# A change to a kernel

A Trainium2 kernel in raw Bass. Each change is traced through the code before it is run; then its result is given, and at the end why.

## The inputs

From the reference program:

~~~python
kernel_name = 'mk_sandwich_d1_jaxref_r4_f94bd4'
~~~

The reference program's inputs, by name, type and shape:

~~~text
L0_attn_hidden_states: float32 [4, 1024, 256]
L0_attn_Wq: float32 [256, 256]
L0_attn_Wk: float32 [256, 256]
L0_attn_Wv: float32 [256, 256]
L0_attn_Wb: float32 [4, 256]
L0_attn_conv_q: float32 [256, 4]
L0_attn_conv_k: float32 [256, 4]
L0_attn_conv_v: float32 [256, 4]
L0_attn_fir_s: float32 [4, 64, 3]
L0_attn_fir_m: float32 [4, 64, 15]
L0_attn_fir_l: float32 [4, 64, 63]
L0_attn_gate_w: float32 [4, 5, 256]
L0_attn_gate_b: float32 [4, 5]
L0_attn_log_temp: float32 [4, 1]
L0_attn_eps_param: float32 [4, 1]
L0_attn_norm_w: float32 [64]
L0_attn_Wo: float32 [256, 256]
L0_ffn_W_r: float32 [256, 256]
L0_ffn_W_k: float32 [256, 256]
L0_ffn_W_v: float32 [256, 256]
L0_ffn_mu_r: float32 [256]
L0_ffn_mu_k: float32 [256]
~~~

## The kernel

This version passes the check below. Parts that the changes do not touch are left out, as marked.

~~~python
from contextlib import ExitStack
import concourse.bass as bass
from concourse import mybir
F32 = mybir.dt.float32
ALU = mybir.AluOpType
ACT = mybir.ActivationFunctionType
AX = mybir.AxisListType.X
P = 128
B, L, D, H = 4, 1024, 256, 4
DK = D // H
C = 64
N = L // C
HALVES = D // P
PAIRS = H // 2
U = PAIRS * B
G4 = B
BLK = B * N
TAPS = 4
PAD = TAPS - 1
LP = L + PAD
NG = 6
# ... lines 22 to 27 left out
HALF = C // 2
# ... lines 29 to 31 left out
TILES = D // 4
# ... lines 33 to 35 left out
FG = D // GC
EPS, L2EPS = 1e-5, 1e-6
G_SHIFTED, G_STEPS = 5, 11
C_R, C_ID, C_UP, C_ONE = 0, 64, 192, 256
NONE = 4
NCONST = C_ONE + NONE
NSMALL = 3 * HALVES * TAPS + 2 * HALVES + 1 + PAIRS * 5 + 2 * PAIRS
def build(nc, x, out, wgate, consts, smalls, wq, wk, wv, wo, wr, wfk, wfv, fl, fms):
    ctx = ExitStack()
    with ctx:
        def sb(name, shape):
            return ctx.enter_context(nc.sbuf_tensor(name, shape, F32))
# ... lines 48 to 54 stand in the diff
        cst = sb("cst", [P, NCONST])
        ident = cst[:, C_ID:C_ID + P]
        rstack = cst[:, C_R:C_R + C]
# ... lines 58 to 64 stand in the diff
        norm_w = small[:, 28:29]
        gb = small[:, 29:39].rearrange("p (r g) -> p r g", r=PAIRS)
        inv_temp = small[:, 39:41]
        mix_eps = small[:, 41:43]
        neg_half = sb("neg_half", [P, U])
        powers = sb("powers", [P, 2, U])
        mix_scale = sb("mix_scale", [P, PAIRS])
# ... lines 72 to 77 stand in the diff
        vwin = arena[:, 0:A_V].rearrange("p (c w) -> p c w", w=BLK)
        toep = arena[:, A_V:A_V + A_T].rearrange("p (i f c t) -> p i f c t", i=2, f=NF, c=GC)
        def carve(whole, at, *shape):
            n = 1
            for k in shape:
                n *= k
            view = whole[:, at[0]:at[0] + n]
            at[0] += n
            if len(shape) == 2:
                return view.rearrange("p (a b) -> p a b", b=shape[1])
            if len(shape) == 3:
                return view.rearrange("p (a b c) -> p a b c", b=shape[1], c=shape[2])
            return view
        M_TILES = L // P
# ... lines 92 to 102 stand in the diff
        G_blk, Y_blk, Y_tok, W_u = carve(seq, sc, HALF, HALF), carve(seq, sc, HALF, HALF), carve(seq, sc, 2 * U, C), carve(seq, sc, 2 * U, C)
        G_off, Q_off = carve(seq, sc, 2 * U, HALF), carve(seq, sc, U, HALF)
        prod = carve(seq, sc, HALF * HALF // 4)
        ssel = carve(seq, sc, RING, 2, U)
        beta_at = sc[0]
        beta_T = carve(seq, sc, PAIRS, P)
        beta_blk = carve(seq, sc, GROUPS, HALF)
        d2_blk = carve(seq, sc, 1, HALF)
        sf = [0]
        fprod = carve(seq, sf, 2 * FPAIRS, 2 * ROW)
        fsum = carve(seq, sf, 2 * FPAIRS, P)
        fgate = carve(seq, sf, PAIRS, 2 * ROW)
# ... lines 115 to 118 left out
        stats_a = sb("stats_a", [P, M_TILES, 6])
        mv_a = sb("mv_a", [P, M_TILES, 2])
        ve_a = sb("ve_a", [P, M_TILES])
        rs_a = sb("rs_a", [P, M_TILES])
        cva = sb("cva", [P, 2, 256])
        ac = [0]
        def take(*shape):
            return carve(arena, ac, *shape)
        kq, atT = take(RING * U, 2, C), take(RING * U, C)
        xwin, cv, sq, G_tok = take(2 * HALVES, B, C + PAD), take(4, B, C), take(2 * U, C), take(2 * U, C)
        v_c, vp, S, rest, ut, ov, o1, o2, osq, o_n, oT, k_tok = (take(U, DK) for _ in range(12))
        x_in, t1, xn2, th, f2, t3, y_out = (take(2, D) for _ in range(7))
        rk = take(2, U)
        qs, oms, ro = (take(1, U) for _ in range(3))
        xf = take(HALVES, B, C + 1)
# ... lines 134 to 136 left out
        kq5 = kq.rearrange("p (s u) i t -> p s u i t", s=RING)
        atT4 = atT.rearrange("p (s u) t -> p s u t", s=RING)
# ... lines 139 to 147 stand in the diff
            "beta_mm", "beta_T", "beta_out", "beta_in",
            "state_zero", "window_even_in", "window_odd_in", "v_in", "x_in", *(f"{k}_{x}" for k in ("proj", "tap", "conv", "silu", "square") for x in KQ),
# ... lines 150 to 155 left out
        block = ctx.enter_context(nc.Block())
        x4 = x.rearrange("b (n t) c -> b n t c", t=C)
# ... lines 158 to 164 stand in the diff
            return n % RING
        def group_first(n):
# ... lines 167 to 174 left out
        def units(ap, k=C):
            return ap.rearrange("p (u k) -> p u k", k=k)
# ... lines 177 to 213 stand in the diff
            def window_in(m):
                if m >= N:
# ... lines 216 to 219 left out
                for hf in range(HALVES):
                    sp.dma_start(xwin4[:, m % 2, hf], xnT_dram[:, hf, :, C * m:C * m + C + PAD]).then_inc(
                        s["window_odd_in" if m % 2 else "window_even_in"], 16)
# ... lines 223 to 229 stand in the diff
                    for j in range(2):
                        sp.dma_start(x_in[HH[bb], j, :], x4[2 * j + bb, n]).then_inc(s["x_in"], 16)
            def rows_out(n):
                sp.wait_ge(s["y_out"], n + 1)
                for bb in range(2):
                    for j in range(2):
                        sp.dma_start(out4[2 * j + bb, n], y_out[HH[bb], j, :]).then_inc(s["stored"], 16)
# ... lines 237 to 241 left out
            def blocks_in(g):
# ... lines 243 to 245 left out
                for i in range(GROUP):
                    m = GROUP * g + i
                    for half in range(2):
                        for hh in range(2):
                            at_ = 32 * i + 16 * half + 8 * hh
                            first = m * P * U * C + hh * C * U * C + half * (HALF * U * C + HALF)
                            src = bass.AP(g_dram.tensor, g_dram.offset + first, [[C, U], [U * C, HALF], [1, HALF]])
                            sp.dma_start(G_blk[at_:at_ + U], src).then_inc(s["g_blk_in"], 16)
# ... lines 254 to 256 left out
            def solved_in(n):
# ... lines 258 to 263 left out
                for hh in range(2):
                    rows = slice(C * hh, C * hh + HALF)
                    src = bass.AP(g_dram.tensor, g_dram.offset + n * P * U * C + hh * C * U * C + HALF,
                                  [[U * C, HALF], [C, U], [1, HALF]])
                    sp.dma_start(G_off4[rows, n % 2], src).then_inc(landed, 16)
                    for half in range(2):
                        rows = slice(C * hh + HALF * half, C * hh + HALF * half + HALF)
                        first = g * P * HALF * HALF + (32 * i + 16 * half + 8 * hh) * HALF * HALF
                        src = bass.AP(y_dram.tensor, y_dram.offset + first, [[HALF, HALF], [HALF * HALF, U], [1, HALF]])
                        sp.dma_start(Y_tok4[rows, n % 2, :, HALF * half:HALF * half + HALF], src).then_inc(landed, 16)
            sp.wait_ge(s["beta_T"], PAIRS)
            for pr in range(PAIRS):
                for q in range(4):
                    hh, half = divmod(q, 2)
                    dst = bass.AP(beta_dram.tensor, beta_dram.offset + HALF * (16 * half + 8 * hh + G4 * pr),
                                  [[HALF, B], [HALF * P // GROUP, N], [1, HALF]])
                    sp.dma_start(dst, beta_T[0:BLK, pr, HALF * q:HALF * q + HALF]).then_inc(s["beta_out"], 16)
            sp.wait_ge(s["beta_out"], 16 * 4 * PAIRS)
# ... lines 282 to 289 stand in the diff
            values_in(0)
            rows_in(0)
            def chunk_step(n):
                m = n + LEAD
                if 0 <= n and n + 2 <= N:
                    values_in(n + 1)
                if m < N:
# ... lines 297 to 300 left out
                if 0 <= n + 2 < N and n + 2 >= 0:
# ... lines 302 to 306 left out
                if 0 <= n and n + 1 < N:
                    rows_in(n + 1)
            for n in range(-LEAD, N + 1):
                chunk_step(n)
            sp.wait_ge(s["stored"], 64 * N)
        @block.gpsimd
        def _(pool):
# ... lines 314 to 329 stand in the diff
                pool.wait_ge(s["fir_prod"], 2 * h + 2)
                if h >= FPAIRS:
# ... lines 332 to 342 left out
            def row_gate(g, n):
                return gates[:, g, :, :].rearrange("p r (b n) -> p (r b) n", n=N)[:, :, bass.ds(n, 1)]
            def norms(n):
# ... lines 346 to 348 left out
                pool.tensor_tensor(rk, ssel[:, slot_of(n)], powers[:, :, :], ALU.pow).then_inc(s["norms"], 1)
                pool.wait_ge(s["norms"], 2 * n + 1)
                pool.wait_ge(s["o1"], n)
# ... lines 352 to 364 stand in the diff
                pool.wait_ge(s["ov"], 2 * n + 1)
                ov4 = ov.rearrange("p u (d o) -> p u d o", o=1)
                pool.tensor_tensor(ov4, ov4, local, ALU.add).then_inc(s["ov"], 1)
            STEPS = HALF - 1
# ... lines 369 to 377 left out
            def solve_column(g, j):
                rows, cols = HALF - 1 - j, j + 1
                done = 2 * STEPS * g + 2 * j
# ... lines 381 to 386 left out
                if j:
                    pool.wait_ge(s["solve"], done)
                pool.tensor_tensor(part, below, above, ALU.mult).then_inc(s["solve"], 1)
                pool.wait_ge(s["solve"], done + 1)
                last = pool.tensor_tensor(into, into, part, ALU.add)
                last.then_inc(s["solve"], 1)
                if j == STEPS - 1:
                    pool.wait_ge(s["solve"], done + 2)
                    pool.nop().then_inc(s["solved"], 1)
            def power(n, src_sem, per, dst_sem, dst, src, k):
                pool.wait_ge(s[src_sem], n * per + per)
                pool.tensor_tensor(dst, src, half8 if k == U else neg_half[:, 0:k], ALU.pow).then_inc(s[dst_sem], 1)
# ... lines 399 to 418 left out
            def chunk_step(n):
# ... lines 420 to 423 left out
                if now:
                    power(n, "oms", 2, "ro", ro, oms, U)
# ... lines 426 to 438 left out
                    power(n, "st2", 3, "r2", rs[:, 1], ve[:, 1], 2)
            for n in range(-LEAD, N + 1):
# ... lines 441 to 456 stand in the diff
                act.wait_ge(s["a_vT"], b * 8 + (i - 1 if i >= 2 else 0))
                act.activation(cva[:, i % 2, :], bank[2 + i % 2][:, PAD:PAD + 256], ACT.Copy,
# ... lines 459 to 465 stand in the diff
                act.wait_ge(s["a_win"], b * 8 + i + 1)
                act.activation(vwin[:, P * (i % 2):P * (i % 2) + P, bass.ds(b * N + 4 * (i // 2), 4)],
# ... lines 468 to 508 stand in the diff
            act.wait_ge(s["beta_mm"], 1)
            for pr in range(PAIRS):
                act.activation(beta_T[0:BLK, pr, :], bank[6 + pr][0:BLK, 2 * ROW:2 * ROW + P], ACT.Copy).then_inc(s["beta_T"], 1)
            for m in range(TILES // 4):
                act.wait_ge(s["fir_turn"], 4 * m + 4)
                act.activation(fir[:, 8 * (m % 8):8 * (m % 8) + 8, m // 8, :],
                               bank[4 + m % 2][:, :].rearrange("p (d w) -> p d w", w=BLK), ACT.Copy).then_inc(s["fir_out"], 1)
            act.wait_ge(s["fir_mm"], TILES)
            def tap(m, t):
                act.wait_ge(s["proj_" + KQ[t]], m + 1)
                act.wait_ge(s["silu_" + KQ[t]], m)
                act.activation(cv[:, t], bank[t % 2][:, 0:B * (C + PAD)].rearrange("p (b t) -> p b t", b=B)[:, :, PAD:],
                               ACT.Copy, scale=conv_w[:, 1 - t // 2, t % 2, PAD:PAD + 1]).then_inc(s["tap_" + KQ[t]], 1)
            def silu(m, t):
                kind, g = t // 2, t % 2
# ... lines 524 to 526 left out
                act.activation(kq5[:, slot_of(m), grp(g), kind, :], cv[:, t], ACT.Silu).then_inc(s["silu_" + KQ[t]], 1)
            def square(m, t):
                kind, g = t // 2, t % 2
                act.wait_ge(s["silu_" + KQ[t]], m + 1)
                act.wait_ge(s["sumsq_" + "kq"[kind]], m)
                act.activation(sq[:, U * kind + G4 * g:U * kind + G4 * g + G4, :], kq5[:, slot_of(m), grp(g), kind, :],
                               ACT.Square).then_inc(s["square_" + KQ[t]], 1)
            def gram_out(m, g):
# ... lines 535 to 538 left out
                act.activation(G_tok4[:, m % 2, grp(g), :], units(bank[2][:, :], P)[:, :, 0:C], ACT.Copy).then_inc(s[f"g_tok_{g}"], 1)
            def ktok_out(n):
                act.wait_ge(s["ktr"], n + 1)
                act.wait_ge(s["state"], n)
                act.activation(k_tok, units(bank[0][:, :]), ACT.Copy).then_inc(s["ktok"], 1)
            def off_out(n):
                act.wait_ge(s["off_a"], n + 1)
                act.wait_ge(s["off_b"], n)
                act.activation(Q_off, bank[3][:, 0:U * HALF].rearrange("p (u k) -> p u k", k=HALF), ACT.Copy).then_inc(s["q_off"], 1)
            def u_out(n):
                act.wait_ge(s["umm"], n * 1 + 1)
                act.activation(ut, units(bank[4][:, :]), ACT.Copy).then_inc(s["ut"], 1)
            def state_out(n):
                act.wait_ge(s["state"], n * 1 + 1)
                act.wait_ge(s["omm"], n * 1 + 1)
                act.activation(S, units(bank[7][:, :]), ACT.Copy).then_inc(s["S"], 1)
# ... lines 555 to 557 left out
            def oT_out(n):
                act.wait_ge(s["oT_mm"], n * 1 + 1)
                act.activation(oT, units(bank[4][:, :]), ACT.Copy, scale=norm_w[:, 0:1]).then_inc(s["oT"], 1)
            def xf_out(n):
                act.wait_ge(s["xT"], n * 1 + 1)
                act.wait_ge(s["halo"], n * 1 + 1)
                for hf in range(HALVES):
                    act.activation(xf[:, hf, :, 1:], bank[4][:, 256 * hf:256 * hf + 256].rearrange("p (b t) -> p b t", b=B),
                                   ACT.Copy).then_inc(s["xf"], 1)
# ... lines 567 to 619 left out
                    gram_out(m, 1)
            for n in range(-LEAD, N + 1):
# ... lines 622 to 652 stand in the diff
                        nc.vector.scalar_tensor_tensor(cva[:, i, :], bank[2 + i][:, j:j + 256],
# ... lines 654 to 677 stand in the diff
                ins.then_inc(s["g_step"], 1)
                dve.wait_ge(s["g_step"], steps[0])
            mixing = gates[:, 0:5]
            mx4 = gmax[:, :, :].rearrange("p r (w o) -> p o r w", o=1).broadcast_to((P, 5, PAIRS, BLK))
            def gates_shifted():
                dve.wait_ge(s["a_gate_out"], 8 * B)
                dve.wait_ge(s["g_exp"], 1)
                then(nc.vector.tensor_scalar(mix_eps[:, :], mix_eps[:, :], 0.0, 0.2, ALU.max, ALU.min))
                then(nc.vector.tensor_scalar(mix_scale[:, :], mix_eps[:, :], -5.0, 1.0, ALU.mult, ALU.add))
                for g in range(5):
                    for pr in range(PAIRS):
                        last = nc.vector.tensor_scalar(gates[:, g, pr, :], gates[:, g, pr, :], gb[:, pr, g:g + 1],
                                                       inv_temp[:, pr:pr + 1], ALU.add, ALU.mult)
                then(last)
# ... lines 692 to 702 stand in the diff
            then(nc.vector.reciprocal(gmax[:, :, :], gmax[:, :, :]))
            for pr in range(PAIRS):
                last = nc.vector.tensor_scalar(gmax[:, pr, :], gmax[:, pr, :], mix_scale[:, pr:pr + 1], None, ALU.mult)
            then(last)
            then(nc.vector.tensor_tensor(mixing, mixing, mx4, ALU.mult))
            for pr in range(PAIRS):
                last = nc.vector.tensor_scalar(mixing[:, :, pr, :], mixing[:, :, pr, :], mix_eps[:, pr:pr + 1], None, ALU.add)
# ... lines 710 to 719 stand in the diff
                if q >= 2 * FPAIRS:
                    dve.wait_ge(s["fir_sum"], (q - 2 * FPAIRS) // 2 + 1)
# ... lines 722 to 727 left out
            def per_row(ap, g=None):
                v = ap.rearrange("p a (u o) -> p (a u) o", o=1)
                return v.broadcast_to((P, U, C)) if g is None else v[:, grp(g)].broadcast_to((P, G4, C))
            def conv(n, t):
                ps = bank[t % 2][:, 0:B * (C + PAD)].rearrange("p (b t) -> p b t", b=B)
                for j in range(PAD):
# ... lines 734 to 775 left out
            def rest_in(n):
# ... lines 777 to 779 left out
                nc.vector.tensor_tensor(rest, vp, units(bank[4][:, :]), ALU.subtract).then_inc(s["rest"], 1)
            def o_scaled(n):
# ... lines 782 to 784 left out
                nc.vector.tensor_tensor(o1, units(bank[5][:, :]), per_row(qs), ALU.mult).then_inc(s["o1"], 1)
# ... lines 786 to 790 left out
            def o_meansq(n):
# ... lines 792 to 794 left out
                nc.vector.tensor_scalar(oms[:, 0], oms[:, 0], 1.0 / DK, EPS, ALU.mult, ALU.add).then_inc(s["oms"], 1)
# ... lines 796 to 798 left out
                nc.vector.tensor_tensor(o_n, o2, per_row(ro), ALU.mult).then_inc(s["on"], 1)
# ... lines 800 to 907 left out
            for n in range(-LEAD, N + 1):
                chunk_step(n)
        @block.tensor
# ... lines 911 to 974 stand in the diff
                    pe.wait_ge(s["toep_odd_in" if g % 2 else "toep_even_in"], 32 * (g // 2 + 1))
                if q >= 4:
                    pe.wait_ge(s["fir_prod"], q - 3)
                out_ = bank[q % 4][:, 0:2 * ROW].rearrange("p (f w) -> p f w", f=NF)
                for hh in range(2):
                    for i in range(2):
                        d = 2 * dp + i
                        cin = (GC // 2) * hh + d % (GC // 2)
                        last = mm(out_[HH[i], :, 64 * hh:64 * hh + C], vwin[:, P * pr + 64 * hh + d, :],
                                  toep[:, g % 2, :, cin, :], start=True, stop=True)
                last.then_inc(s["fir_mm"], 1)
            def fir_turn(q):
# ... lines 987 to 989 left out
                nc.tensor.transpose(bank[4 + q // 4 % 2][:, P * (q % 4):P * (q % 4) + P], fsum[:, q % (2 * FPAIRS), :],
                                    ident).then_inc(s["fir_turn"], 1)
            def fir_gates(pr):
# ... lines 993 to 997 left out
            def beta_turn():
                for pr in range(PAIRS):
                    pe.wait_ge(s["fgate"], pr + 1)
                    last = mm(bank[6 + pr][0:BLK, 2 * ROW:2 * ROW + P], gates[:, 5, pr, :], ident, start=True, stop=True)
# ... lines 1002 to 1014 left out
            pe.wait_ge(s["fir_prod"], TILES)
# ... lines 1016 to 1021 stand in the diff
            def proj(m, kind, g):
                if kind == 0:
# ... lines 1024 to 1031 left out
                for kh in range(HALVES):
                    last = mm(bank[g][:, 0:B * (C + PAD)], w["kq"[kind]][:, kh, P * g:P * g + P],
                              xwin4[:, m % 2, kh], start=(kh == 0), stop=(kh == 1))
                last.then_inc(s["proj_" + KQ[2 * kind + g]], 1)
            def sumsq(m, kind):
                for x in KQ[2 * kind:2 * kind + 2]:
                    pe.wait_ge(s["square_" + x], m + 1)
                pe.wait_ge(s["conv_q1"], 3 * m + 3)
                for u in range(U):
# ... lines 1041 to 1043 left out
                last.then_inc(s["sumsq_" + "kq"[kind]], 1)
            def k_turn(n):
                pe.wait_ge(s["silu_k0"], n + 1)
                pe.wait_ge(s["silu_k1"], n + 1)
                pe.wait_ge(s["conv_q0"], 3 * min(n - 1 + LEAD, N - 1) + 3)
# ... lines 1049 to 1126 left out
            def y_rows(n):
                pe.wait_ge(s["oT"], n + 1)
                pe.wait_ge(s["rl"], n)
                tokens(oT.rearrange("p (r b) t -> p r (b t)", r=PAIRS), w["o"], bank[5]).then_inc(s["ymm"], 1)
            def x_turn(n):
                pe.wait_ge(s["xn2"], n + 1)
                pe.wait_ge(s["ut"], min(n + 2, N))
# ... lines 1134 to 1139 left out
            def ffn_k(n):
                pe.wait_ge(s["mix_k"], 2 * n + 2)
                pe.wait_ge(s["t1"], n + 1)
                pe.wait_ge(s["o1"], min(n + 2, N))
# ... lines 1144 to 1152 left out
            def ffn_v(n):
                pe.wait_ge(s["ka"], n * 1 + 1)
                pe.wait_ge(s["th"], n * 1 + 1)
                tokens(ka, w["fv"], bank[6]).then_inc(s["vmm"], 1)
# ... lines 1157 to 1198 left out
def constants():
# ... lines 1200 to 1203 left out
    c[:, C_ID:C_ID + P] = np.eye(P)
# ... lines 1205 to 1208 left out
def kernel(**inputs):
    import numpy as np
    import concourse.bacc as bacc
    from concourse.bass_utils import run_bass_kernel_spmd
    g = {k[3:]: np.asarray(v) for k, v in inputs.items()}
    order = np.arange(D).reshape(PAIRS, 2, 2 * C // GC, GC // 2).transpose(0, 2, 1, 3).reshape(D)
    def padded(f):
        taps = f.reshape(D, -1)[order].T
        rows = np.zeros((ROWS, D), f.dtype)
        rows[P - taps.shape[0]:P] = taps
        at = np.arange(P)[:, None] + np.arange(C - 1, -1, -1)
        return rows.reshape(ROWS, FG, GC)[at].transpose(2, 0, 3, 1)
    def per_head(v):
# ... lines 1222 to 1228 stand in the diff
        "smalls": np.concatenate([
            *(g[k].reshape(HALVES, P, TAPS).transpose(1, 0, 2).reshape(P, -1) for k in ("attn_conv_q", "attn_conv_k", "attn_conv_v")),
            *(g[k].reshape(HALVES, P).T for k in ("ffn_mu_r", "ffn_mu_k")),
            np.tile(g["attn_norm_w"], 2)[:, None],
            *(per_head(g[k]) for k in ("attn_gate_b", "attn_log_temp", "attn_eps_param"))], axis=1),
        "fl": padded(g["attn_fir_l"]),
        "fms": np.stack([padded(g["attn_fir_m"]), padded(g["attn_fir_s"])], axis=2)[:, MS0:],
    }
    arrays = {k: np.ascontiguousarray(v) for k, v in arrays.items()}
    nc = bacc.Bacc("TRN2", target_bir_lowering=False, num_devices=1)
    a = {k: nc.dram_tensor(k, v.shape, F32, kind="ExternalInput").ap() for k, v in arrays.items()}
    out = nc.dram_tensor("out", (B, L, D), F32, kind="ExternalOutput").ap()
    build(nc, a["x"], out, *(a[k] for k in (
        "wgate", "consts", "smalls", "wq", "wk", "wv", "wo", "wr", "wfk", "wfv", "fl", "fms")))
    r = run_bass_kernel_spmd(nc, [arrays], core_ids=[0])
    return r.results[0]["out"]
~~~

## The check

Each version is built for the chip and then run in the instruction-level simulator with its race detector on. The run must end, and the outputs must be finite and agree with the reference within bounds. A version can fail by a data race, a semaphore race, a deadlock, NaN or inf, wrong values, a read of memory that it has not written, or a refusal by the build. The simulator fills memory that was never written with NaN and refuses most reads of bytes that still belong to an earlier tile.

## Change 1, to the kernel above

~~~diff
--- before.py
+++ after.py
@@ -48,7 +48,7 @@
         def sem(name):
             return ctx.enter_context(nc.semaphore(name))
         xnT_dram = nc.dram_tensor("xnT_scratch", (P, HALVES, B, LP), F32, kind="Internal").ap()
-        v_dram = nc.dram_tensor("v_scratch", (N, P, U, DK), F32, kind="Internal").ap()
+        v_dram = nc.dram_tensor("v_scratch", (N, C, PAIRS, B, P), F32, kind="Internal").ap()
         g_dram = nc.dram_tensor("gram_scratch", (N, P, U * C), F32, kind="Internal").ap()
         y_dram = nc.dram_tensor("solved_scratch", (GROUPS, P, HALF * HALF), F32, kind="Internal").ap()
         beta_dram = nc.dram_tensor("beta_scratch", (GROUPS, P, HALF), F32, kind="Internal").ap()
@@ -58,7 +58,7 @@
         up = cst[:, C_UP:C_UP + C]
         ones = cst[:, C_ONE:C_ONE + NONE]
         w = {k: sb("w_" + k, [P, HALVES, D]) for k in ("q", "k", "v", "o", "r", "fk", "fv")}
-        w_gate = sb("w_gate", [P, HALVES, H * NG])
+        w_gate = sb("w_gate", [P, HALVES, 32])
         small = sb("small", [P, NSMALL])
         conv_w = small[:, 0:24].rearrange("p (i h k) -> p i h k", i=3, h=HALVES)
         mu = small[:, 24:28].rearrange("p (i h) -> p i h", i=2)
@@ -72,6 +72,7 @@
         gates = sb("gates", [P, NG, PAIRS, BLK])
         gmax = sb("gmax", [P, PAIRS, BLK])
         fir = sb("fir", [P, DK, PAIRS, BLK])
+        fir_flat = fir.rearrange("p d r w -> p (d r w)")
         A_V = BLK * D
         A_T = 2 * NF * C * GC
         arena = sb("arena", [P, A_V + A_T])
@@ -92,11 +93,13 @@
         SA = 2 * M_TILES * D + HALVES * LP + HALVES * (C + L) + N * PAIRS * DK
         seq = sb("seq", [P, SA])
         sa = [0]
-        xa = carve(seq, sa, M_TILES, D)
+        sx = [0]
+        xa2 = [carve(seq, sa, M_TILES, D), carve(fir_flat, sx, M_TILES, D)]
         xna = carve(seq, sa, M_TILES, D)
-        xnT = carve(seq, sa, HALVES, LP)
+        xnT2 = [carve(seq, sa, HALVES, LP), carve(fir_flat, sx, HALVES, LP)]
         vT = carve(seq, sa, HALVES, C + L)
-        vb = carve(seq, sa, N, PAIRS, DK)
+        vb2 = [carve(seq, sa, N // 2, PAIRS, P), carve(fir_flat, sx, N // 2, PAIRS, P)]
+        gT = carve(fir_flat, sx, 2 * P)
         sc = [0]
         dx, xr, xk, rl, ka = (carve(seq, sc, HALVES, B * C) for _ in range(5))
         x1 = carve(seq, sc, 2, 2, D)
@@ -139,9 +142,9 @@
         xwin4 = xwin.rearrange("p (s h) b t -> p s h b t", s=2)
         bank = [ctx.enter_context(nc.psum_tensor(f"bank{i}", [P, 512], F32)) for i in range(8)]
         s = {n: sem(n) for n in (
-            "consts_in", "weights_in", "half_set", "pads_set",
-            "xa_in", "a_stats", "a_rs", "a_normed", "a_xT", "a_xT_out", "a_xT_stored", "a_proj",
-            "a_tap", "a_conv", "a_vT", "a_win", "a_win_out", "a_vb", "a_vb_stored", "a_gate",
+            "consts_in", "wv_in", "small_in", "wgate_in", "weights_in", "half_set", "pads_set",
+            "xa_first_in", "xa_last_in", "a_stats", "a_rs", "a_normed", "a_xT", "a_xT_out", "xT_even_stored", "xT_odd_stored", "a_proj",
+            "a_tap", "a_conv", "a_vT", "a_win", "a_win_out", "a_vb", "vb_even_stored", "vb_odd_stored", "a_gate", "a_gT", "a_gturn",
             "a_gate_out",
             "g_step", "g_exp",
             "toep_zero", "toep_even_in", "toep_odd_in", "fir_mm", "fir_prod", "fir_add", "fir_sum", "fir_turn", "fir_out", "fgate_mm", "fgate",
@@ -158,7 +161,7 @@
         out4 = out.rearrange("b (n t) c -> b n t c", t=C)
         UPPER = [slice(0, 32), slice(64, 96)]
         HH = [slice(0, 64), slice(64, 128)]
-        N_W = 7 + 1 + 1
+        N_W = 6
         def grp(g):
             return slice(G4 * g, G4 * g + G4)
         def slot_of(n):
@@ -177,37 +180,44 @@
         @block.sync
         def _(sp):
             xam = [x[b].rearrange("(m p) c -> p m c", p=P) for b in range(B)]
-            sp.dma_start(xa, xam[0]).then_inc(s["xa_in"], 16)
+            def rows_of(b, h):
+                if b >= 2:
+                    sp.wait_ge(s["a_normed"], 8 * (b - 2) + 4 * h + 4)
+                sp.dma_start(xa2[b % 2][:, 4 * h:4 * h + 4], xam[b][:, 4 * h:4 * h + 4]).then_inc(s["xa_last_in" if h else "xa_first_in"], 16)
+            rows_of(0, 0)
             sp.dma_start(cst[:, :], consts).then_inc(s["consts_in"], 16)
-            for key, src in (("v", wv), ("q", wq), ("k", wk), ("o", wo), ("r", wr), ("fk", wfk), ("fv", wfv)):
+            rows_of(0, 1)
+            sp.dma_start(w["v"][:, :, :], wv.rearrange("(h p) d -> p h d", p=P)).then_inc(s["wv_in"], 16)
+            sp.dma_start(small[:, :], smalls).then_inc(s["small_in"], 16)
+            sp.dma_start(w_gate[:, :, :], wgate.rearrange("(h p) d -> p h d", p=P)).then_inc(s["wgate_in"], 16)
+            rows_of(1, 0)
+            rows_of(1, 1)
+            for key, src in (("q", wq), ("k", wk), ("o", wo), ("r", wr), ("fk", wfk), ("fv", wfv)):
                 sp.dma_start(w[key][:, :, :], src.rearrange("(h p) d -> p h d", p=P)).then_inc(s["weights_in"], 16)
-            sp.dma_start(w_gate[:, :, :], wgate.rearrange("(h p) d -> p h d", p=P)).then_inc(s["weights_in"], 16)
-            sp.dma_start(small[:, :], smalls).then_inc(s["weights_in"], 16)
             def load(g):
                 landed = s["toep_odd_in" if g % 2 else "toep_even_in"]
                 sp.dma_start(toep[:, g % 2, 0], fl[g]).then_inc(landed, 16)
                 sp.dma_start(toep[MS0:P, g % 2, 1:3], fms[g]).then_inc(landed, 16)
-            x_flat = x.rearrange("b (m p) c -> p b m c", p=P)
-            v_dst = v_dram.rearrange("n p (r b) d -> p r b n d", b=B)
-            sp.wait_ge(s["toep_zero"], 1)
-            load(0)
-            load(1)
+            v_dst = v_dram.rearrange("(n two) t r b k -> two t r b n k", two=2)
             def xT_store(b):
                 sp.wait_ge(s["a_xT_out"], b * 4 + 4)
-                sp.dma_start(xnT_dram[:, :, b, :], xnT).then_inc(s["a_xT_stored"], 16)
+                sp.dma_start(xnT_dram[:, :, b, :], xnT2[b % 2]).then_inc(s["xT_odd_stored" if b % 2 else "xT_even_stored"], 16)
             def v_store(b):
-                sp.wait_ge(s["a_vb"], b * 16 + 16)
+                sp.wait_ge(s["a_vb"], b * 8 + 8)
                 for pr in range(PAIRS):
-                    sp.dma_start(v_dst[:, pr, b], vb[:, :, pr, :]).then_inc(s["a_vb_stored"], 16)
-            def sequence(b):
+                    for par in range(2):
+                        sp.dma_start(v_dst[par][:, pr, b], vb2[b % 2][HH[par], :, pr, :]).then_inc(
+                            s["vb_odd_stored" if b % 2 else "vb_even_stored"], 16)
+            for b in range(B):
                 xT_store(b)
-                sp.wait_ge(s["a_normed"], b * 8 + 8)
-                sp.dma_start(xa, x_flat[:, b + 1]).then_inc(s["xa_in"], 16)
+                if b + 2 < B:
+                    rows_of(b + 2, 0)
+                    rows_of(b + 2, 1)
                 v_store(b)
-            for b in range(B - 1):
-                sequence(b)
-            xT_store(B - 1)
-            v_store(B - 1)
+                if b == 0:
+                    sp.wait_ge(s["toep_zero"], 1)
+                    load(0)
+                    load(1)
             for g in range(2, FG):
                 sp.wait_ge(s["fir_mm"], (g - 1) * PER)
                 load(g)
@@ -223,7 +233,8 @@
             def values_in(n):
                 sp.wait_ge(s["vp"], n)
                 sp.wait_ge(s["ov"], 2 * n)
-                sp.dma_start(v_c, v_dram[n]).then_inc(s["v_in"], 16)
+                for hh in range(2):
+                    sp.dma_start(v_c[HH[hh]], v_dram[n][:, :, :, HH[hh]].rearrange("t r b d -> t (r b) d")).then_inc(s["v_in"], 16)
             def rows_in(n):
                 sp.wait_ge(s["x1"], n)
                 for bb in range(2):
@@ -282,8 +293,9 @@
             sp.dma_start(beta_blk, bass.AP(beta_dram.tensor, beta_dram.offset, [[HALF, P], [HALF * P, GROUPS], [1, HALF]])).then_inc(
                 s["beta_in"], 16)
             sp.wait_ge(s["fir_mm"], TILES)
-            sp.wait_ge(s["a_xT_stored"], 16 * B)
-            sp.wait_ge(s["a_vb_stored"], 32 * B)
+            for par in ("even", "odd"):
+                sp.wait_ge(s[f"xT_{par}_stored"], 16 * 2)
+                sp.wait_ge(s[f"vb_{par}_stored"], 64 * 2)
             window_in(0)
             window_in(1)
             sp.wait_ge(s["fir_out"], TILES // 4)
@@ -314,16 +326,18 @@
             pool.memset(neg_half[:, :], -0.5).then_inc(s["half_set"], 1)
             pool.memset(powers[:, 0], 0.5).then_inc(s["half_set"], 1)
             pool.memset(powers[:, 1], -0.5).then_inc(s["half_set"], 1)
-            pool.memset(xnT[:, :, 0:PAD], 0.0).then_inc(s["pads_set"], 1)
+            for i in range(2):
+                pool.memset(xnT2[i][:, :, 0:PAD], 0.0).then_inc(s["pads_set"], 1)
             pool.memset(vT[:, :, 0:C], 0.0).then_inc(s["pads_set"], 1)
             pool.memset(arena[:, A_V:A_V + A_T], 0.0).then_inc(s["toep_zero"], 1)
             half8 = neg_half[:, 0:U].rearrange("p (a u) -> p a u", a=1)
             pool.wait_ge(s["half_set"], 3)
-            def sequence(b):
-                pool.wait_ge(s["a_stats"], b * 3 + 3)
-                pool.tensor_tensor(rs_a[:, :], ve_a[:, :], neg_half[:, 0:M_TILES], ALU.pow).then_inc(s["a_rs"], 1)
+            def a_power(b, h):
+                pool.wait_ge(s["a_stats"], 6 * b + 3 * h + 3)
+                pool.tensor_tensor(rs_a[:, 4 * h:4 * h + 4], ve_a[:, 4 * h:4 * h + 4], neg_half[:, 0:4], ALU.pow).then_inc(s["a_rs"], 1)
             for b in range(B):
-                sequence(b)
+                for h in range(2):
+                    a_power(b, h)
             for h in range(TILES // 2):
                 pair = slice(2 * (h % FPAIRS), 2 * (h % FPAIRS) + 2)
                 parts = fprod[:, pair, :].rearrange("p q (f w) -> p q f w", f=NF)
@@ -352,13 +366,13 @@
                 pool.tensor_tensor(qs.rearrange("p a (u o) -> p (a u) o", o=1), row_gate(3, n),
                                    rk[:, 1].rearrange("p (u o) -> p u o", o=1), ALU.mult).then_inc(s["norms"], 1)
             def values(n):
-                pool.wait_ge(s["v_in"], 16 * n + 16)
+                pool.wait_ge(s["v_in"], 32 * n + 32)
                 pool.wait_ge(s["norms"], 2 * n + 1)
                 pool.wait_ge(s["rest"], n)
                 pool.tensor_tensor(vp, v_c, rk[:, 0].rearrange("p (u o) -> p u o", o=1).broadcast_to((P, U, DK)),
                                    ALU.mult).then_inc(s["vp"], 1)
             def direct(n):
-                pool.wait_ge(s["v_in"], 16 * n + 16)
+                pool.wait_ge(s["v_in"], 32 * n + 32)
                 local = fir[:, :, :, :].rearrange("p d r (b n) -> p (r b) d n", n=N)[:, :, :, n:n + 1]
                 pool.wait_ge(s["o2"], n)
                 pool.tensor_tensor(ov, v_c, row_gate(4, n).broadcast_to((P, U, DK)), ALU.mult).then_inc(s["ov"], 1)
@@ -441,16 +455,16 @@
                 chunk_step(n)
         @block.scalar
         def _(act):
-            act.wait_ge(s["weights_in"], 16 * N_W)
-            act.wait_ge(s["pads_set"], 2)
+            act.wait_ge(s["small_in"], 16)
+            act.wait_ge(s["pads_set"], 3)
             act.activation(inv_temp[:, :], inv_temp[:, :], ACT.Exp, scale=-1.0).then_inc(s["g_exp"], 1)
             def a_xT_out(b, q):
                 act.wait_ge(s["a_xT"], b * 4 + q + 1)
-                if q == 0:
-                    act.wait_ge(s["a_proj"], b * 8)
-                    act.wait_ge(s["a_gate"], b * 1)
-                    act.wait_ge(s["a_xT_stored"], b * 16)
-                act.activation(xnT[:, :, PAD + 256 * q:PAD + 256 * q + 256],
+                if q == 0 and b >= 2:
+                    act.wait_ge(s["a_proj"], (b - 1) * 8)
+                    act.wait_ge(s["a_gate"], b - 1)
+                    act.wait_ge(s["xT_odd_stored" if b % 2 else "xT_even_stored"], 16 * (b // 2))
+                act.activation(xnT2[b % 2][:, :, PAD + 256 * q:PAD + 256 * q + 256],
                                bank[q % 2][:, :].rearrange("p (h t) -> p h t", h=HALVES), ACT.Copy).then_inc(s["a_xT_out"], 1)
             def a_tap(b, i):
                 act.wait_ge(s["a_proj"], b * 8 + i + 1)
@@ -459,7 +473,8 @@
                                scale=conv_w[:, 2, i % 2, PAD:PAD + 1]).then_inc(s["a_tap"], 1)
             def a_silu(b, i):
                 act.wait_ge(s["a_conv"], b * 24 + 6 * (i // 2) + 5 + i % 2)
-                act.wait_ge(s["a_win"], b * 8)
+                if b:
+                    act.wait_ge(s["a_win"], (b - 1) * 8 + min(2 * (i // 2) + 4, 8))
                 act.activation(vT[:, i % 2, C + 256 * (i // 2):C + 256 * (i // 2) + 256], cva[:, i % 2, :],
                                ACT.Silu).then_inc(s["a_vT"], 1)
             def a_win_out(b, i):
@@ -468,41 +483,70 @@
                                bank[4 + i % 2][:, :].rearrange("p (k c) -> p c k", k=4), ACT.Copy).then_inc(s["a_win_out"], 1)
             def a_vb(b, i):
                 q, pr = i // 2, i % 2
-                act.wait_ge(s["a_vb_stored"], b * 32)
+                if b >= 2:
+                    act.wait_ge(s["vb_odd_stored" if b % 2 else "vb_even_stored"], 64 * (b // 2))
                 act.wait_ge(s["a_win"], b * 8 + i + 1)
-                for hh in range(2):
-                    act.activation(vb[HH[hh], 4 * q:4 * q + 4, pr, :], units(bank[4 + pr][64:128, :], P)[:, :, HH[hh]],
-                                   ACT.Copy).then_inc(s["a_vb"], 1)
-            def gates_exp():
+                act.activation(vb2[b % 2][:, 2 * q:2 * q + 2, pr, :],
+                               bank[4 + pr][:, :].rearrange("p (n two c) -> p n two c", two=2, c=P)[:, :, 1, :], ACT.Copy).then_inc(s["a_vb"], 1)
+            def a_gT_out(b):
+                act.wait_ge(s["a_gate"], b + 1)
+                act.wait_ge(s["a_gturn"], b)
+                act.activation(gT, bank[6][:, 0:2 * P], ACT.Copy).then_inc(s["a_gT"], 1)
+            def gates_exponent():
                 act.wait_ge(s["a_gate_out"], 8 * B)
                 act.activation(gates[:, 5], gates[:, 5], ACT.Tanh, scale=0.5).then_inc(s["g_exp"], 1)
                 act.wait_ge(s["g_step"], G_SHIFTED)
                 act.activation(gates[:, 0:5], gates[:, 0:5], ACT.Exp).then_inc(s["g_exp"], 1)
+            def gates_exp(b):
+                if b == B - 1:
+                    gates_exponent()
             def sequence(b):
-                a_xT_out(b, 0)
-                a_xT_out(b, 1)
-                for q in range(4):
-                    a_tap(b, 2 * q)
-                    a_tap(b, 2 * q + 1)
-                    if q < 2:
-                        a_xT_out(b, q + 2)
-                    a_silu(b, 2 * q)
-                    a_silu(b, 2 * q + 1)
-                    if b == B - 1 and q == 3:
-                        gates_exp()
-                    if q >= 1:
-                        for i in (2 * q - 2, 2 * q - 1):
-                            a_win_out(b, i)
-                            a_vb(b, i)
-                for i in (6, 7):
-                    a_win_out(b, i)
-                    a_vb(b, i)
+                if 0 <= b < B:
+                    a_xT_out(b, 0)
+                    a_xT_out(b, 1)
+                    a_tap(b, 0)
+                    a_tap(b, 1)
+                    a_xT_out(b, 2)
+                    a_silu(b, 0)
+                    a_silu(b, 1)
+                    a_tap(b, 2)
+                    a_tap(b, 3)
+                    a_xT_out(b, 3)
+                    a_silu(b, 2)
+                    a_silu(b, 3)
+                    a_win_out(b, 0)
+                    a_vb(b, 0)
+                    a_win_out(b, 1)
+                    a_vb(b, 1)
+                    a_tap(b, 4)
+                    a_tap(b, 5)
+                    a_gT_out(b)
+                    a_silu(b, 4)
+                    a_silu(b, 5)
+                    a_win_out(b, 2)
+                    a_vb(b, 2)
+                    a_win_out(b, 3)
+                    a_vb(b, 3)
+                    a_tap(b, 6)
+                    a_tap(b, 7)
+                    gates_exp(b)
+                    a_silu(b, 6)
+                    a_silu(b, 7)
+                    a_win_out(b, 4)
+                    a_vb(b, 4)
+                    a_win_out(b, 5)
+                    a_vb(b, 5)
+                    a_win_out(b, 6)
+                    a_vb(b, 6)
+                    a_win_out(b, 7)
+                    a_vb(b, 7)
             for b in range(B):
                 sequence(b)
             act.wait_ge(s["a_win"], 8 * B)
-            act.wait_ge(s["a_gate"], B)
-            act.wait_ge(s["a_xT_stored"], 16 * B)
-            act.wait_ge(s["a_vb_stored"], 32 * B)
+            act.wait_ge(s["a_gturn"], B)
+            for par in ("even", "odd"):
+                act.wait_ge(s[f"xT_{par}_stored"], 16 * 2)
+                act.wait_ge(s[f"vb_{par}_stored"], 64 * 2)
             for pr in range(PAIRS):
                 act.wait_ge(s["fgate_mm"], pr + 1)
                 act.activation(fgate[:, pr, :], bank[6 + pr][:, 0:2 * ROW], ACT.Copy).then_inc(s["fgate"], 1)
@@ -622,31 +666,34 @@
                 chunk_step(n)
         @block.vector
         def _(dve):
-            dve.wait_ge(s["weights_in"], 16 * N_W)
-            dve.wait_ge(s["consts_in"], 16)
-            def a_row_stats(b):
-                dve.wait_ge(s["xa_in"], b * 16 + 16)
-                dve.wait_ge(s["a_normed"], b * 8)
-                for m in range(M_TILES):
-                    last = nc.vector.bn_stats(stats_a[:, m, :], xa[:, m, :])
+            def a_row_stats(b, h):
+                tiles = range(4 * h, 4 * h + 4)
+                done = 6 * b + 3 * h
+                dve.wait_ge(s["xa_last_in" if h else "xa_first_in"], b * 16 + 16)
+                if b:
+                    dve.wait_ge(s["a_normed"], 8 * (b - 1) + 4 * h + 4)
+                for m in tiles:
+                    last = nc.vector.bn_stats(stats_a[:, m, :], xa2[b % 2][:, m, :])
                 last.then_inc(s["a_stats"], 1)
-                dve.wait_ge(s["a_stats"], b * 3 + 1)
-                for m in range(M_TILES):
+                dve.wait_ge(s["a_stats"], done + 1)
+                for m in tiles:
                     last = nc.vector.bn_aggr(mv_a[:, m, :], stats_a[:, m, :])
                 last.then_inc(s["a_stats"], 1)
-                dve.wait_ge(s["a_stats"], b * 3 + 2)
-                nc.vector.tensor_scalar(ve_a[:, :].rearrange("p (m o) -> p m o", o=1), mv_a[:, :, 1:2], EPS, None,
+                dve.wait_ge(s["a_stats"], done + 2)
+                nc.vector.tensor_scalar(ve_a[:, 4 * h:4 * h + 4].rearrange("p (m o) -> p m o", o=1), mv_a[:, 4 * h:4 * h + 4, 1:2], EPS, None,
                                         ALU.add).then_inc(s["a_stats"], 1)
-            def a_norm(b):
-                dve.wait_ge(s["a_rs"], b * 1 + 1)
-                dve.wait_ge(s["a_xT"], b * 4)
-                for m in range(M_TILES):
-                    nc.vector.tensor_scalar(xna[:, m, :], xa[:, m, :], mv_a[:, m, 0:1], rs_a[:, m:m + 1],
+            def a_norm(b, q):
+                dve.wait_ge(s["a_rs"], 2 * b + q // 2 + 1)
+                if b:
+                    dve.wait_ge(s["a_xT"], 4 * (b - 1) + q + 1)
+                for m in (2 * q, 2 * q + 1):
+                    nc.vector.tensor_scalar(xna[:, m, :], xa2[b % 2][:, m, :], mv_a[:, m, 0:1], rs_a[:, m:m + 1],
                                             ALU.subtract, ALU.mult).then_inc(s["a_normed"], 1)
             def a_conv(b, q):
                 for j in range(PAD):
                     for i in range(2):
                         if j == 0:
+                            dve.wait_ge(s["small_in"], 16)
                             dve.wait_ge(s["a_tap"], b * 8 + 2 * q + i + 1)
                         else:
                             dve.wait_ge(s["a_conv"], b * 24 + 6 * q + 2 * (j - 1) + i + 1)
@@ -654,24 +701,36 @@
                                                        conv_w[:, 2, i, j:j + 1], cva[:, i, :],
                                                        ALU.mult, ALU.add).then_inc(s["a_conv"], 1)
             def a_gates(b):
-                dve.wait_ge(s["a_gate"], b * 1 + 1)
-                dst = gates.rearrange("p g r (b m two) -> p b g r m two", b=B, two=2)
+                dve.wait_ge(s["a_gturn"], b + 1)
+                dst = gates.rearrange("p g r (b j k two) -> p b g r j k two", b=B, two=2, k=2)
                 for par in range(2):
-                    src = bank[6][HH[par], 0:M_TILES * H * NG].rearrange("p (m h g) -> p h g m", h=H, g=NG)
+                    src = bank[6][HH[par], 2 * P:4 * P].rearrange("p (k j x) -> p x j k", k=2, x=32)
                     for hh in range(2):
                         for pr in range(PAIRS):
-                            nc.vector.tensor_copy(dst[HH[hh], b, :, pr, :, par], src[:, 2 * pr + hh]).then_inc(s["a_gate_out"], 1)
-            def sequence(b, more):
-                for q in range(4):
-                    a_conv(b, q)
-                    if more and q == 2:
-                        a_row_stats(b + 1)
-                    if q == 2:
-                        a_gates(b)
-                        if not more:
-                            gates_shifted()
-                    if more and q == 3:
-                        a_norm(b + 1)
+                            h = 2 * pr + hh
+                            nc.vector.tensor_copy(dst[HH[hh], b, :, pr, :, :, par], src[:, NG * h:NG * h + NG]).then_inc(s["a_gate_out"], 1)
+            def gates_shift(b):
+                if b == B - 1:
+                    gates_shifted()
+            def sequence(b):
+                if 0 <= b < B:
+                    a_conv(b, 0)
+                    a_conv(b, 1)
+                if 0 <= b + 1 < B:
+                    a_row_stats(b + 1, 0)
+                if 0 <= b < B:
+                    a_conv(b, 2)
+                if 0 <= b + 1 < B:
+                    a_row_stats(b + 1, 1)
+                if 0 <= b < B:
+                    a_gates(b)
+                    gates_shift(b)
+                    a_conv(b, 3)
+                if 0 <= b + 1 < B:
+                    a_norm(b + 1, 0)
+                    a_norm(b + 1, 1)
+                    a_norm(b + 1, 2)
+                    a_norm(b + 1, 3)
             steps = [0]
             def then(ins):
                 steps[0] += 1
@@ -692,11 +751,8 @@
                 then(nc.vector.tensor_reduce(gmax[:, :, :], mixing.rearrange("p g r w -> p r w g"), AX, ALU.max))
                 then(nc.vector.tensor_tensor(mixing, mixing, mx4, ALU.subtract))
                 assert steps[0] == G_SHIFTED
-            a_row_stats(0)
-            a_norm(0)
-            for b in range(B - 1):
-                sequence(b, True)
-            sequence(B - 1, False)
+            for b in range(-1, B):
+                sequence(b)
             dve.wait_ge(s["a_gate_out"], 8 * B)
             dve.wait_ge(s["g_exp"], 3)
             then(nc.vector.tensor_reduce(gmax[:, :, :], mixing.rearrange("p g r w -> p r w g"), AX, ALU.add))
@@ -710,10 +766,12 @@
             then(last)
             then(nc.vector.tensor_scalar(gates[:, 5], gates[:, 5], 0.5, 0.5, ALU.mult, ALU.add))
             assert steps[0] == G_STEPS
+            dve.wait_ge(s["consts_in"], 16)
             dve.wait_ge(s["a_win"], 8 * B)
             dve.wait_ge(s["a_gate"], B)
-            dve.wait_ge(s["a_xT_stored"], 16 * B)
-            dve.wait_ge(s["a_vb_stored"], 32 * B)
+            for par in ("even", "odd"):
+                dve.wait_ge(s[f"xT_{par}_stored"], 16 * 2)
+                dve.wait_ge(s[f"vb_{par}_stored"], 64 * 2)
             dve.wait_ge(s["fgate"], PAIRS)
             for q in range(TILES):
                 dve.wait_ge(s["fir_mm"], q + 1)
@@ -911,64 +969,76 @@
         def _(pe):
             mm = nc.tensor.matmul
             pe.wait_ge(s["consts_in"], 16)
-            pe.wait_ge(s["weights_in"], 16 * N_W)
             def a_xT(b, q):
                 pe.wait_ge(s["a_normed"], b * 8 + 2 * q + 2)
-                pe.wait_ge(s["a_xT_out"], b * 4 + (q - 1 if q >= 1 else 0))
+                if 4 * b + q >= 2:
+                    pe.wait_ge(s["a_xT_out"], b * 4 + q - 1)
                 for hf in range(HALVES):
                     for k in range(2):
                         last = nc.tensor.transpose(bank[q % 2][:, 256 * hf + P * k:256 * hf + P * k + P],
                                                    xna[:, 2 * q + k, P * hf:P * hf + P], ident)
                 last.then_inc(s["a_xT"], 1)
             def a_proj(b, q):
+                pe.wait_ge(s["wv_in"], 16)
                 pe.wait_ge(s["a_xT_out"], b * 4 + q + 1)
                 for oh in range(2):
-                    i = 2 * q + oh
-                    pe.wait_ge(s["a_conv"], b * 24 + (6 * (q - 1) + 5 + oh if i >= 2 else 0))
+                    if b or q:
+                        pe.wait_ge(s["a_conv"], b * 24 + 6 * (q - 1) + 5 + oh)
                     for kh in range(HALVES):
                         last = mm(bank[2 + oh][:, 0:PAD + 256], w["v"][:, kh, P * oh:P * oh + P],
-                                  xnT[:, kh, 256 * q:256 * q + 256 + PAD], start=(kh == 0), stop=(kh == 1))
+                                  xnT2[b % 2][:, kh, 256 * q:256 * q + 256 + PAD], start=(kh == 0), stop=(kh == 1))
                     last.then_inc(s["a_proj"], 1)
             def a_win(b, i):
                 q, pr = i // 2, i % 2
                 pe.wait_ge(s["a_vT"], b * 8 + i + 1)
-                pe.wait_ge(s["a_win_out"], b * 8 + (i - 1 if i >= 2 else 0))
-                pe.wait_ge(s["a_vb"], b * 16 + (2 * (i - 1) if i >= 2 else 0))
+                if 8 * b + i >= 2:
+                    pe.wait_ge(s["a_win_out"], b * 8 + i - 1)
+                    pe.wait_ge(s["a_vb"], b * 8 + i - 1)
                 for k in range(4):
                     at_ = C * (4 * q + k)
                     last = nc.tensor.transpose(bank[4 + pr][:, P * k:P * k + P], vT[:, pr, at_:at_ + P], ident)
                 last.then_inc(s["a_win"], 1)
             def a_gate(b):
-                pe.wait_ge(s["a_gate_out"], b * 8)
-                for m in range(M_TILES):
-                    for kh in range(HALVES):
-                        last = mm(bank[6][:, H * NG * m:H * NG * (m + 1)], xnT[:, kh, PAD + P * m:PAD + P * m + P],
-                                  w_gate[:, kh, :], start=(kh == 0), stop=(kh == 1))
+                pe.wait_ge(s["wgate_in"], 16)
+                pe.wait_ge(s["a_xT_out"], b * 4 + 4)
+                if b:
+                    pe.wait_ge(s["a_gate_out"], 8 * b)
+                for kh in range(HALVES):
+                    for j in range(4):
+                        last = mm(bank[6][32 * j:32 * j + 32, 0:2 * P], w_gate[:, kh, :],
+                                  xnT2[b % 2][:, kh, PAD + 256 * j:PAD + 256 * j + 256], start=(kh == 0), stop=(kh == 1))
                 last.then_inc(s["a_gate"], 1)
+            def a_gate_turn(b):
+                pe.wait_ge(s["a_gT"], b + 1)
+                for k in range(2):
+                    last = nc.tensor.transpose(bank[6][:, 2 * P + P * k:2 * P + P * k + P], gT[:, P * k:P * k + P], ident)
+                last.then_inc(s["a_gturn"], 1)
             def sequence(b):
-                a_xT(b, 0)
-                a_xT(b, 1)
-                a_proj(b, 0)
-                a_xT(b, 2)
-                a_proj(b, 1)
-                a_win(b, 0)
-                a_win(b, 1)
-                a_xT(b, 3)
-                a_proj(b, 2)
-                a_win(b, 2)
-                a_win(b, 3)
-                a_gate(b)
-                a_proj(b, 3)
-                a_win(b, 4)
-                a_win(b, 5)
-                a_win(b, 6)
-                a_win(b, 7)
+                if 0 <= b < B:
+                    a_xT(b, 0)
+                    a_xT(b, 1)
+                    a_proj(b, 0)
+                    a_xT(b, 2)
+                    a_proj(b, 1)
+                    a_win(b, 0)
+                    a_win(b, 1)
+                    a_xT(b, 3)
+                    a_proj(b, 2)
+                    a_gate(b)
+                    a_win(b, 2)
+                    a_win(b, 3)
+                    a_gate_turn(b)
+                    a_proj(b, 3)
+                    a_win(b, 4)
+                    a_win(b, 5)
+                    a_win(b, 6)
+                    a_win(b, 7)
             for b in range(B):
                 sequence(b)
             pe.wait_ge(s["a_win_out"], 8 * B)
             pe.wait_ge(s["a_gate_out"], 8 * B)
             pe.wait_ge(s["a_conv"], 24 * B)
-            pe.wait_ge(s["a_vb"], 16 * B)
+            pe.wait_ge(s["a_vb"], 8 * B)
             def fir_tile(q):
                 g, pr, dp = q // PER, q // (TILES // 2), q % (TILES // 2)
                 if q % PER == 0:
@@ -1016,6 +1086,7 @@
             pe.wait_ge(s["fir_out"], TILES // 4)
             pe.wait_ge(s["state_zero"], 1)
             pe.wait_ge(s["beta_T"], PAIRS)
+            pe.wait_ge(s["weights_in"], 16 * N_W)
             for z in (7, 3):
                 for hf in range(HALVES):
                     mm(bank[z][:, 256 * hf:256 * hf + 256], ident, xf[:, 0, 0:B, 0:C], start=True, stop=True)
@@ -1222,7 +1293,7 @@
         return np.repeat(v.reshape(PAIRS, 2, -1).transpose(1, 0, 2).reshape(2, -1), C, axis=0)
     arrays = {
         "x": g["attn_hidden_states"],
-        "wgate": np.concatenate([g["attn_gate_w"], g["attn_Wb"][:, None, :]], axis=1).reshape(H * NG, D).T,
+        "wgate": np.pad(np.concatenate([g["attn_gate_w"], g["attn_Wb"][:, None, :]], axis=1).reshape(H * NG, D).T, ((0, 0), (0, 32 - H * NG))),
         "consts": constants(),
         "wq": g["attn_Wq"].T, "wk": g["attn_Wk"].T, "wv": g["attn_Wv"].T, "wo": g["attn_Wo"].T,
         "wr": g["ffn_W_r"].T, "wfk": g["ffn_W_k"].T, "wfv": g["ffn_W_v"].T,
~~~

### Trace

1. Hunks in order.
 - v_dram becomes (N, C, PAIRS, B, P).
 - w_gate is widened to 32 columns.
 - fir_flat views fir. xa2, xnT2 and vb2 become pairs, copy 1 carved from fir; gT is carved there too.
 - Semaphores: weights are split into wv_in, small_in, wgate_in and weights_in (N_W = 6); xa into first and last halves; stores into even and odd; a_gT and a_gturn are new.
 - Sync: half loads, stores, values_in with two DMAs.
 - Pool: three pads, a_power per half, v_in counted by 32.
 - Scalar, vector and tensor queues: new orders and waits. The gate matmul goes to bank 6 by column tile, then gT, then a transpose into bank 6.
 - Host: wgate padded to 32.

2. Space in fir. fir holds DK*PAIRS*BLK = 64*2*64 = 8192 floats per partition. Carved: xa 8*256 = 2048; xnT 2*1027 = 2054; vb 8*2*128 = 2048; gT 256. The sum is 6406, which fits. In seq, vb[0] is (N//2)*PAIRS*P = 2048 and SA reserves N*PAIRS*DK = 2048. Equal. w_gate grows by 2*8 floats.

3. Does fir get written while these views live? fir_out writes follow fir_turn, whose tile work follows the tensor queue's end-of-phase waits. The scalar queue waits a_win at 8B, a_gturn at B and all stores before that. xa2[1] is last read by a_norm(3), and a_normed precedes a_xT and hence a_win. gT is last read by a_gate_turn(3), covered by a_gturn. xnT2[1] is last read by a_gate(3) and a_proj(3,3), earlier on the same queue than the matmuls that lead to a_win = 32. Closed. seq views reused by fprod follow DVE's waits on a_win, a_gate, the stores and fgate.

4. xa loads. rows_of(2,0) waits a_normed >= 4: tiles 0 to 3 of b=0. rows_of(3,1) waits 8+8 = 16, good. xa_first_in: is the wait b*16+16 exact with two loads in flight? rows_of(0,0) and rows_of(1,0) both increment xa_first_in and are issued with no wait between. DVE waits xa_first_in >= 16 in a_row_stats(0,0). The Trainium skill's DMA page says two in-flight DMAs on one semaphore can fill each other's count, so 16 can be met by a mixture. Is anything between them closing that? rows_of for b < 2 has no wait; cst, rows_of(0,1), wv, small and wgate stand between, all issued without waits. So the value 16 may be met by parts of the second load while the first is unfinished.

5. Does the original code use the same pattern elsewhere? A wait for 16 on consts_in is single. window_in: parity split, two DMAs per parity, and the next of that parity presumably gated by waits in left-out lines. load(g): toep_even_in and toep_odd_in are split, with load(2) after fir_mm. v_in: values_in(n+1) waits vp and ov, which follow the landing. x_in: rows_in(n) waits x1. The kernel splits by parity throughout precisely where two transfers are in flight; in this change xT_even/odd and vb_even/odd are split by b parity too. xa is split by half, not by b. So xa_first_in can hold the b=0 and b=1 loads in flight together. Here intermediate waits at 16 face a total of 32.

6. Could something order them indirectly? rows_of(1,0) is issued by sync with only DMA starts ahead and no wait_ge. The pre-existing sync code before it has none either. The semaphore increments for b=0 and b=1 on xa_first_in are therefore unordered with each other and with DVE's wait at 16. The same holds for xa_last_in. Later, rows_of(2,0) waits a_normed >= 4, implying DVE saw xa_first_in >= 16 only; the b=1 load may still be in flight when b=2 is issued, so the wait at 32 has the same doubt.

7. Stores: xT_even_stored increments come from b=0 and b=2. Scalar waits at b=2 for 16; b=2's store needs a_xT_out = 12, which comes after that wait. Ordered. vb_even_stored: four DMAs of 16 each, wait 64; b=2's store needs a_vb = 24, after a wait on 64. Closed. wgate_in, small_in and wv_in are single. weights_in waits the whole 96.

8. Scalar and tensor order, b=0. Tensor: xT0, xT1, proj0, xT2, proj1, win0, win1, xT3, proj2, gate, win2, win3, gate_turn, proj3. a_xT(0,2) waits a_xT_out 1. proj1 needs a_xT_out 2 and a_conv 5, 6, which need tap 0 and 1. win0 needs a_vT 1. xT3 needs a_xT_out 2. gate needs a_xT_out 4, issued on scalar after tap 3; tap 3 needs proj 4. But scalar's a_xT_out(0,3) needs xT3 (fifth group on tensor, after win1), whose a_vT 2 comes from silu 1, earlier on scalar. No cycle. win2 waits a_vb >= 1 and a_win_out >= 1: scalar's a_win_out(0), a_vb(0) precede. gate_turn needs a_gT, placed after taps 4 and 5, which need proj2. a_silu(0,4) follows. proj3 waits a_conv 17 and 18. a_gates needs a_gturn, and a_conv(0,3) comes after it on DVE; tensor reaches gate_turn before proj3. Closed. At b=3, gates_exponent needs g_step 5, issued by DVE after a_gates; conv 3 comes afterwards. Acyclic.

9. DVE cross-sequence: sequence(-1) does row_stats(0,0), (0,1), then a_norm(0,..). a_row_stats(0,1) overwrites nothing of half 0. a_norm(1,0) waits a_xT >= 1, and before it tiles 0 and 1 of xna are read by a_xT(0,0) only. a_norm(b+1) comes after conv(b,3): proj3 needs only earlier work. Pool a_power(1,0) waits a_stats 9; rs_a is overwritten after a_row_stats(1,0), which waited a_normed 4. Fine.

10. Gates. The output at partitions 32j, M=32, N=256 sits in four column tiles of bank 6, and start flags are per quadrant. Token 256j+128k+p after the transpose lies at partition p, column 256+128k+32j+x. The destination index is b, j, k, two with par = p//64: chunk 4j+2k+par. Matches. kh runs outside j, so each quadrant sees its own start then accumulate. Banks 0 and 1 for xT, 2 and 3 for proj and 4 and 5 for win still have waits for their last readers.

11. Bank 6 with b+1: the matmul waits a_gate_out 8b, after the DVE reads; scalar's read of columns 0 to 255 precedes the transposes through a_gT. v_dram: chunk 4q+2n+two with vT shifted by one chunk; the stored half is the odd 128-column block, whose partitions are (par, time). Two chunks for each tile: n index 2q..2q+1, par 0 or 1, giving chunk 2n+par. The block k=1 spans offset C to 3C past 4q, that is chunks 4q and 4q+1 of the sequence after the C padding. k=3 gives 4q+2 and 4q+3. Consistent.

12. Weighing: deadlock, layout and reuse hold. What remains is step 4: xa_first_in and xa_last_in each receive two unordered DMA increments while DVE waits at 16. This is present on every schedule that the race detector examines, at the first wait of the vector queue. The forecast is a semaphore race.

Verdict before the run: it fails with a semaphore race (chance of passing: 8 in 100).

### Result

The version failed with a semaphore race.

~~~text
SemaphoreRace: DVE (I-3485) waits for semaphore $107 xa_first_in >= 16, which can be met by SP (I-52) (incremented it to 16) and also by SP (I-58) (incremented it to 32): on hardware the wait may pass after either.
~~~

## Trying a fix

Step 4 found it: DVE (I-3485) waits for `xa_first_in` >= 16, I-52 is `rows_of(0, 0)` and I-58 `rows_of(1, 0)`, both in flight. `xa_last_in` has the same slip. Each `xa2` copy needs its own semaphores, which keep the early loads that a wait between them would delay.

~~~diff
--- before.py
+++ after.py
@@ -144,5 +144,6 @@
         s = {n: sem(n) for n in (
             "consts_in", "wv_in", "small_in", "wgate_in", "weights_in", "half_set", "pads_set",
-            "xa_first_in", "xa_last_in", "a_stats", "a_rs", "a_normed", "a_xT", "a_xT_out", "xT_even_stored", "xT_odd_stored", "a_proj",
+            "xa_even_first_in", "xa_even_last_in", "xa_odd_first_in", "xa_odd_last_in",
+            "a_stats", "a_rs", "a_normed", "a_xT", "a_xT_out", "xT_even_stored", "xT_odd_stored", "a_proj",
             "a_tap", "a_conv", "a_vT", "a_win", "a_win_out", "a_vb", "vb_even_stored", "vb_odd_stored", "a_gate", "a_gT", "a_gturn",
             "a_gate_out",
@@ -184,5 +185,6 @@
                 if b >= 2:
                     sp.wait_ge(s["a_normed"], 8 * (b - 2) + 4 * h + 4)
-                sp.dma_start(xa2[b % 2][:, 4 * h:4 * h + 4], xam[b][:, 4 * h:4 * h + 4]).then_inc(s["xa_last_in" if h else "xa_first_in"], 16)
+                landed = s[f"xa_{'odd' if b % 2 else 'even'}_{'last' if h else 'first'}_in"]
+                sp.dma_start(xa2[b % 2][:, 4 * h:4 * h + 4], xam[b][:, 4 * h:4 * h + 4]).then_inc(landed, 16)
             rows_of(0, 0)
             sp.dma_start(cst[:, :], consts).then_inc(s["consts_in"], 16)
@@ -670,5 +672,5 @@
                 tiles = range(4 * h, 4 * h + 4)
                 done = 6 * b + 3 * h
-                dve.wait_ge(s["xa_last_in" if h else "xa_first_in"], b * 16 + 16)
+                dve.wait_ge(s[f"xa_{'odd' if b % 2 else 'even'}_{'last' if h else 'first'}_in"], 16 * (b // 2) + 16)
                 if b:
                     dve.wait_ge(s["a_normed"], 8 * (b - 1) + 4 * h + 4)
~~~

Each of the four semaphores now receives two loads, `b` and `b + 2`. The second is issued only after `a_normed` reaches a count that DVE produces after its wait at 16, so the waits at 16 and 32 are each unambiguous. Two more semaphores are taken; the left-out names keep the total unseen. A second fault in the reordered phase, such as the column-tiled gate matmul, is the main remaining risk. Chance of passing: 84 in 100.

The patched version passed the check.

The run confirms that four semaphores, one for each parity and half, remove the race; the patched version was not run on a chip. The patch cures the fault, adds no order and keeps the early `rows_of(1, h)` loads. The `xa_last_in` split was not tested alone, but the code shows the same slip there. The orders of the gate matmul that the forecast doubted passed too.

## Why change 1 failed

The Trainium skill's DMA page gives the rule behind the message: each engine that a DMA uses adds its own 1, so a later DMA's early completions can fill an earlier one's count. On a chip `bn_stats` could then read rows of `xa2[0]` that have not landed (not run), so a chip is exposed too. The first kernel was safe with one semaphore, because it waited for `a_normed` at `b * 8 + 8` before each next load.

The trace in hindsight. Step 4 decided it, and step 6 rightly found nothing ordering the two loads; its twin on `xa_last_in` is real by the code.

Three slips, none deciding. Step 5, "splits by parity throughout precisely where two transfers are in flight": `weights_in` and `beta_out` each take several transfers in flight without a split, which is safe because each is waited for only at its whole total. Step 8, "fifth group on tensor": `a_xT(b, 3)` is eighth in `sequence`, after xT0, xT1, proj0, xT2, proj1, win0 and win1. Step 11, "Bank 6 with b+1: the matmul waits a_gate_out 8b": `a_gate(b)` waits 8b, so sequence b+1 waits 8b+8.

Step 5 guessed about the left-out window lines. The patched version keeps the gate, store and queue orders of steps 7 to 11, so the check accepts them.

To carry over. When a change lets a second load be issued before the first has been waited for, check that they do not increment one semaphore that a consumer waits on at the first load's count; splitting by half does not separate successive batches.
